# A change to a kernel

A Trainium2 kernel in raw Bass. Each change is traced through the code before it is run; then its result is given, and at the end why.

## The inputs

From the reference program:

~~~python
kernel_name = 'mk_cond_resid_d1_seqx_r4_6d75ab'
_drawn_inputs = setup_inputs
def setup_inputs(seed: int=0):
    np.random.seed(seed)
    _w = jnp.asarray
    def _rec_inputs():
        import jax
        import jax.numpy as jnp
        _rk = jax.random.key(seed)
        x = -0.000125 + 0.9999 * jax.random.normal(jax.random.fold_in(_rk, 1), (4, 512, 256), jnp.float32)
        _lenS = 512 - jax.random.randint(jax.random.fold_in(_rk, 7), (4,), 0, max(1, 512 // 4) + 1, jnp.int32)
        _lenS2 = 512 - jax.random.randint(jax.random.fold_in(_rk, 8), (4,), 0, max(1, 512 // 4) + 1, jnp.int32)
        cond_1024 = -0.00493535 + 1.00056 * jax.random.normal(jax.random.fold_in(_rk, 11), (4, 256), jnp.float32)
        return (x, cond_1024)
    x, cond_1024 = _rec_inputs()
    def _L0_cond_setup():
        import jax, jax.numpy as jnp
        import numpy as np
        D = 256
        H = 256
        N = 64
        T = 128
        def _lstm(x, h0, Wx, Wh, b):
            xW = jnp.einsum('ntd,dk->tnk', x, Wx) + b
            c0 = jnp.zeros_like(h0)
            Hdim = h0.shape[1]
            def step(carry, xw_t):
                prev_h, prev_c = carry
                a = xw_t + prev_h @ Wh
                i = jax.nn.sigmoid(a[:, 0:Hdim])
                f = jax.nn.sigmoid(a[:, Hdim:2 * Hdim])
                o = jax.nn.sigmoid(a[:, 2 * Hdim:3 * Hdim])
                g = jnp.tanh(a[:, 3 * Hdim:4 * Hdim])
                next_c = f * prev_c + i * g
                next_h = o * jnp.tanh(next_c)
                return ((next_h, next_c), next_h)
            _, hs = jax.lax.scan(step, (h0, c0), xW)
            return jnp.transpose(hs, (1, 0, 2))
        key = jax.random.key(seed)
        k1, k2, k3, k4 = jax.random.split(key, 4)
        x = jax.random.normal(k1, (N, T, D), dtype=jnp.float32)
        h0 = jax.random.normal(k2, (N, H), dtype=jnp.float32)
        Wx = jax.random.normal(k3, (D, 4 * H), dtype=jnp.float32) / np.sqrt(D)
        Wh = jax.random.normal(k4, (H, 4 * H), dtype=jnp.float32) / np.sqrt(H)
        b = jnp.zeros((4 * H,), dtype=jnp.float32)
        return {'x': x, 'h0': h0, 'Wx': Wx, 'Wh': Wh, 'b': b}
    _L0_cond_all = _L0_cond_setup()
    _L0_cond_in = {k: v for k, v in _L0_cond_all.items() if k in ('Wx', 'Wh', 'b')}
    del _L0_cond_all
    return {'x': x, 'cond_1024': cond_1024, 'L0_cond_Wx': _L0_cond_in['Wx'], 'L0_cond_Wh': _L0_cond_in['Wh'], 'L0_cond_b': _L0_cond_in['b']}
def setup_inputs(seed=0):
    import zlib
    import numpy as np
    out = dict(_drawn_inputs(seed))
    spreads = {'L0_cond_b': (0.0, 0.1)}
    factors = {}
    for name, (base, spread) in spreads.items():
        noise = np.random.default_rng([zlib.crc32(name.encode()), seed]).standard_normal(out[name].shape)
        drawn = base * np.exp(spread * noise) if base else spread * noise
        out[name] = jnp.asarray(drawn.astype(out[name].dtype))
    for name, factor in factors.items():
        out[name] = (out[name] * factor).astype(out[name].dtype)
    return out
~~~

## The kernel

This version passes the check below.

~~~python
import concourse.bass as bass
from concourse import mybir
from contextlib import ExitStack
def lstm_residual_kernel(nc: bass.Bass, x: bass.AP, cond: bass.AP, w_x: bass.AP, w_h: bass.AP, bias: bass.AP,
                         out: bass.AP):
    f32 = mybir.dt.float32
    ACT = mybir.ActivationFunctionType
    ALU = mybir.AluOpType
    N, T, D = x.shape
    Q, M, R = 4, 2, 32
    QD = M * R
    STEPS = R // N
    I, F, O, G = range(4)
    NG = w_h.shape[1] // D
    W = M * R
    BF, BA, BB, BO = range(4)
    BANKS = (BF, BA, BB, BO)
    GC = len(BANKS) * W
    AB = (BA, BB)
    CHUNKS = T // STEPS
    DMA = 16
    K = 3
    WIN = R + N
    PIECES = [(b, slice(c * GC // 2, (c + 1) * GC // 2)) for b in range(M) for c in range(2)]
    FIRST_PIECE_AT = 3
    ctx = ExitStack()
    with ctx:
        def sb(name, shape):
            return ctx.enter_context(nc.sbuf_tensor(name, shape, f32))
        def ps(name, shape):
            return ctx.enter_context(nc.psum_tensor(name, shape, f32))
        def sem(name):
            return ctx.enter_context(nc.semaphore(name))
        wx_raw = sb("wx_raw", [128, M, NG * D])
        wh_raw = sb("wh_raw", [128, M, NG * D])
        wx = sb("wx", [128, M, Q, GC])
        wh = sb("wh", [128, M, Q, GC])
        bias_raw = sb("bias_raw", [128, NG, QD])
        bias_rows = sb("bias_rows", [128, GC])
        ident = sb("ident", [128, 128])
        h0_rows = sb("h0_rows", [128, QD])
        table_probe = sb("table_probe", [128, 2])
        h0_units = sb("h0_units", [128, QD])
        x_next = sb("x_next", [128, QD])
        x_units = sb("x_units", [128, QD])
        x_here = sb("x_here", [128, QD])
        x_part = sb("x_part", [128, GC])
        tanh_f = sb("tanh_f", [128, M, N])
        tanh_o = sb("tanh_o", [128, M, N])
        half_d = sb("half_d", [128, M, N])
        scan_both = sb("scan_both", [128, M, 2 * K * N])
        scan_in = [scan_both[:, m, :] for m in range(M)]
        cell = sb("cell", [128, M, N, K])
        h_pad = sb("h_pad", [128, M, (STEPS + 1) * WIN])
        h_rows = sb("h_rows", [128, QD])
        y_rows = sb("y_rows", [128, QD])
        gates = [ps(f"gates{k}", [128, 512]) for k in BANKS]
        x_acc = ps("x_acc", [128, 512])
        turned_bank = [ps(f"turned_bank{k}", [128, 512]) for k in range(3)]
        turned = [turned_bank[k][:, 0:W] for k in (0, 1, 2)] + [turned_bank[0][:, W:2 * W]]
        tanh_c = [turned_bank[AB[m]][:, W:W + N] for m in range(M)]
        wx_loaded = [sem(f"wx_loaded{b}") for b in range(M)]
        wh_loaded = [sem(f"wh_loaded{b}") for b in range(M)]
        bias_loaded = sem("bias_loaded")
        h0_loaded = sem("h0_loaded")
        zeroed = sem("zeroed")
        ident_zeroed = sem("ident_zeroed")
        ident_made = sem("ident_made")
        wx_made = sem("wx_made")
        wh_made = sem("wh_made")
        bias_made = sem("bias_made")
        h0_turned = sem("h0_turned")
        x_next_loaded = sem("x_next_loaded")
        x_turned = sem("x_turned")
        x_here_loaded = sem("x_here_loaded")
        x_acc_done = sem("x_acc_done")
        x_part_made = sem("x_part_made")
        h_turned_back = sem("h_turned_back")
        y_made = sem("y_made")
        y_stored = sem("y_stored")
        gates_done = [sem(f"gates_done{k}") for k in BANKS]
        gates_turned = [sem(f"gates_turned{k}") for k in BANKS]
        tanh_f_done = sem("tanh_f_done")
        tanh_ig_done = [sem(f"tanh_ig_done{m}") for m in range(M)]
        kept_done = sem("kept_done")
        forgotten = sem("forgotten")
        cell_done = [sem(f"cell_done{m}") for m in range(M)]
        tanh_done = [sem(f"tanh_done{m}") for m in range(M)]
        h_done = [sem(f"h_done{m}") for m in range(M)]
        block = ctx.enter_context(nc.Block())
        def columns_of(k):
            return slice(k * W, (k + 1) * W)
        def h_at(m, t):
            at = (t % STEPS + 1) * WIN
            return h_pad[:, m, at:at + N]
        def h_stationary(m, t):
            start = STEPS * WIN if t == 0 else t * R
            return h_pad[:, m, start:start + R]
        def x_quadrant(ap, t0, q):
            return ap[:, bass.ds(t0, STEPS), q * QD:(q + 1) * QD].rearrange("n t c -> t n c")
        @block.sync
        def _(sp):
            def load_weights(raw, w, loaded):
                for b in range(M):
                    for q in range(Q):
                        at = q * QD + b * R
                        sp.dma_start(raw[q * R:(q + 1) * R, b, :], w[at:at + R, :]).then_inc(loaded[b], DMA)
            load_weights(wx_raw, w_x, wx_loaded)
            for q in range(Q):
                sp.dma_start(x_next[q * R:(q + 1) * R, :], x_quadrant(x, 0, q)).then_inc(x_next_loaded, DMA)
            load_weights(wh_raw, w_h, wh_loaded)
            def load_next(chunk):
                sp.wait_ge(x_turned, chunk)
                for q in range(Q):
                    sp.dma_start(x_next[q * R:(q + 1) * R, :],
                                 x_quadrant(x, chunk * STEPS, q)).then_inc(x_next_loaded, DMA)
            def load_here(chunk):
                for q in range(Q):
                    sp.dma_start(x_here[q * R:(q + 1) * R, :],
                                 x_quadrant(x, chunk * STEPS, q)).then_inc(x_here_loaded, DMA)
            def store(chunk):
                sp.wait_ge(y_made, chunk + 1)
                for q in range(Q):
                    sp.dma_start(x_quadrant(out, chunk * STEPS, q),
                                 y_rows[q * R:(q + 1) * R, :]).then_inc(y_stored, DMA)
                sp.wait_ge(y_stored, (chunk + 1) * (Q * DMA))
            load_next(1)
            load_here(0)
            with sp.Fori(0, CHUNKS - 2) as k:
                load_next(k + 2)
                store(k)
                load_here(k + 1)
            store(CHUNKS - 2)
            load_here(CHUNKS - 1)
            store(CHUNKS - 1)
        @block.gpsimd
        def _(pool):
            nc.gpsimd.memset(ident[:], 0.0).then_inc(ident_zeroed, 1)
            pool.wait_ge(ident_zeroed, 1)
            nc.gpsimd.affine_select(out=ident[:], in_=ident[:], compare_op=ALU.not_equal, fill=1.0, base=0,
                                    pattern=[[-1, 128]], channel_multiplier=1).then_inc(ident_made, 1)
        @block.scalar
        def _(act):
            for q in range(Q):
                act.dma_start(bias_raw[q * R:(q + 1) * R, :, :],
                              bias.rearrange("(g q c) -> q g c", g=NG, q=Q)[q:q + 1, :, :].broadcast_to(
                                  [R, NG, QD])).then_inc(bias_loaded, DMA)
            act.wait_ge(zeroed, 1)
            for q in range(Q):
                act.dma_start(h0_rows[q * R:q * R + N, :], cond[:, q * QD:(q + 1) * QD]).then_inc(h0_loaded, DMA)
            nc.scalar.activation(table_probe[:, 1:2], table_probe[:, 0:1], ACT.Tanh)
            act.wait_ge(zeroed, 2)
            def of_step(k, t):
                return turned[k].rearrange("p (g c) -> p g c", g=M)[:, :, t * N:(t + 1) * N]
            with act.Fori(0, T, STEPS) as t0:
                for t in range(STEPS):
                    now = t0 + (t + 1)
                    act.wait_ge(gates_turned[BF], now)
                    nc.scalar.activation(tanh_f[:], of_step(BF, t), ACT.Tanh).then_inc(tanh_f_done, 1)
                    for m in range(M):
                        act.wait_ge(gates_turned[AB[m]], now)
                        gap = K * N - 1
                        at = K - 1
                        ig = scan_in[m][:, at:at + 2 * gap].rearrange("p (g c) -> p g c", g=2)[:, :, 0:K * (N - 1) + 1:K]
                        nc.scalar.activation(ig, of_step(AB[m], t), ACT.Tanh).then_inc(tanh_ig_done[m], 1)
                    act.wait_ge(gates_turned[BO], now)
                    nc.scalar.activation(tanh_o[:], of_step(BO, t), ACT.Tanh)
                    for m in range(M):
                        act.wait_ge(cell_done[m], now)
                        nc.scalar.activation(tanh_c[m], cell[:, m, :, K - 1], ACT.Tanh, scale=0.5).then_inc(tanh_done[m], 1)
                    nc.scalar.activation(half_d[:], cell[:, :, :, K - 1], ACT.Copy, scale=0.5).then_inc(kept_done, 1)
        @block.vector
        def _(dve):
            def permute(made, raw, factor):
                nc.vector.tensor_scalar(made[:, :, columns_of(BF)], raw[:, F, :, :], 0.5 * factor, None, ALU.mult)
                pairs = made[:, :, BA * W:(BB + 1) * W].rearrange("p q (m g r) -> p q m g r", m=M, g=2)
                for place, (gate, half) in enumerate(((G, 1.0), (I, 0.5))):
                    nc.vector.tensor_scalar(pairs[:, :, :, place, :], raw[:, gate, :, :].rearrange("p q (m r) -> p q m r", m=M),
                                            half * factor, None, ALU.mult)
                return nc.vector.tensor_scalar(made[:, :, columns_of(BO)], raw[:, O, :, :], 0.5 * factor, None, ALU.mult)
            def permute_matrix(made, raw, b, factor, loaded):
                dve.wait_ge(loaded[b], Q * DMA)
                return permute(made[:, b, :, :], raw[:, b, :].rearrange("p (g q c) -> p g q c", g=NG, q=Q), factor)
            def make_x_part(chunk):
                dve.wait_ge(x_acc_done, chunk + 1)
                nc.vector.tensor_tensor(x_part[:], x_acc[:, 0:GC], bias_rows[:], ALU.add).then_inc(x_part_made, 1)
            nc.vector.memset(table_probe[:], 0.0)
            nc.vector.memset(h0_rows[:], 0.0).then_inc(zeroed, 1)
            nc.vector.memset(half_d[:], 0.0)
            for m in range(M):
                nc.vector.memset(scan_in[m][:, 0:K * N:K], 0.0)
                nc.vector.memset(scan_in[m][:, 1:K * N:K], 1.0)
                nc.vector.memset(scan_in[m][:, K * N:2 * K * N:K], 1.0)
            nc.vector.memset(h_pad[:], 0.0).then_inc(zeroed, 1)
            for b in range(M):
                permute_matrix(wx, wx_raw, b, 1.0, wx_loaded).then_inc(wx_made, 1)
            dve.wait_ge(x_next_loaded, Q * DMA)
            nc.vector.transpose(x_units[:], x_next[:]).then_inc(x_turned, 1)
            dve.wait_ge(bias_loaded, Q * DMA)
            permute(bias_rows[:].rearrange("p (q c) -> p q c", q=1),
                    bias_raw[:].rearrange("p g (q c) -> p g q c", q=1), 1.0).then_inc(bias_made, 1)
            permute_matrix(wh, wh_raw, 0, 0.5, wh_loaded).then_inc(wh_made, 1)
            dve.wait_ge(bias_made, 1)
            make_x_part(0)
            permute_matrix(wh, wh_raw, 1, 0.5, wh_loaded).then_inc(wh_made, 1)
            dve.wait_ge(h0_loaded, Q * DMA)
            nc.vector.transpose(h0_units[:], h0_rows[:]).then_inc(h0_turned, 1)
            dve.wait_ge(h0_turned, 1)
            for m in range(M):
                nc.vector.tensor_scalar(h_at(m, -1), h0_units[:, m * R:m * R + N],
                                        2.0, None, ALU.mult).then_inc(h_done[m], 1)
            def turn_back(chunk):
                for m in range(M):
                    dve.wait_ge(h_done[m], chunk * STEPS + (STEPS + 1))
                nc.vector.transpose(h_rows[:], h_pad[:, :, WIN:].rearrange("p m (t c) -> p m t c", c=WIN)[:, :, :, 0:N]
                                    ).then_inc(h_turned_back, 1)
            def residual(chunk):
                dve.wait_ge(h_turned_back, chunk + 1)
                dve.wait_ge(x_here_loaded, (chunk + 1) * (Q * DMA))
                nc.vector.scalar_tensor_tensor(out=y_rows[:], in0=h_rows[:], scalar=0.5, in1=x_here[:],
                                               op0=ALU.mult, op1=ALU.add).then_inc(y_made, 1)
            def step(chunk, t, first, ahead):
                now = chunk * STEPS + (t + 1)
                if not first and t == 0:
                    turn_back(chunk - 1)
                if not first and t == 1:
                    residual(chunk - 1)
                if ahead and t == 2:
                    dve.wait_ge(x_next_loaded, (chunk + 2) * (Q * DMA))
                    nc.vector.transpose(x_units[:], x_next[:]).then_inc(x_turned, 1)
                if ahead and t == STEPS - 1:
                    make_x_part(chunk + 1)
                def turn(k):
                    dve.wait_ge(gates_done[k], now)
                    nc.vector.transpose(turned[k], gates[k][:, 0:W]).then_inc(gates_turned[k], 1)
                def forget():
                    dve.wait_ge(tanh_f_done, now)
                    nc.vector.scalar_tensor_tensor(out=scan_both[:, :, K * N + K - 1:2 * K * N:K], in0=tanh_f[:], scalar=1.0,
                                                   in1=half_d[:], op0=ALU.add, op1=ALU.mult).then_inc(forgotten, 1)
                def update(m):
                    dve.wait_ge(tanh_ig_done[m], now)
                    dve.wait_ge(forgotten, now)
                    nc.vector.tensor_tensor_scan(cell[:, m, :, :].rearrange("p n k -> p (n k)"), scan_in[m][:, 0:K * N],
                                                 scan_in[m][:, K * N:2 * K * N], 0.0, ALU.mult,
                                                 ALU.add).then_inc(cell_done[m], 1)
                def hidden(m):
                    dve.wait_ge(tanh_done[m], now)
                    nc.vector.scalar_tensor_tensor(out=h_at(m, t), in0=tanh_o[:, m, :], scalar=1.0,
                                                   in1=tanh_c[m], op0=ALU.add,
                                                   op1=ALU.mult).then_inc(h_done[m], 1)
                turn(BF)
                turn(BA)
                turn(BB)
                forget()
                turn(BO)
                update(0)
                update(1)
                hidden(0)
                hidden(1)
            for t in range(STEPS):
                step(0, t, True, True)
            with dve.Fori(1, CHUNKS - 1) as k:
                for t in range(STEPS):
                    step(k, t, False, True)
            for t in range(STEPS):
                step(CHUNKS - 1, t, False, False)
            turn_back(CHUNKS - 1)
            residual(CHUNKS - 1)
        @block.tensor
        def _(pe):
            def x_product(b, columns, chunk):
                opens = (b, columns) == PIECES[0]
                if opens:
                    pe.wait_ge(x_turned, chunk + 1)
                for q in range(Q):
                    last = nc.tensor.matmul(x_acc[q * R:(q + 1) * R, columns], x_units[:, b * R:(b + 1) * R],
                                            wx[:, b, q, columns], start=opens, stop=b == M - 1,
                                            tile_position=(0, q * R), skip_group_check=True)
                if (b, columns) == PIECES[-1]:
                    last.then_inc(x_acc_done, 1)
            def inject(k):
                for q in range(Q):
                    nc.tensor.matmul(gates[k][q * R:(q + 1) * R, 0:W], ident[:, q * R:(q + 1) * R],
                                     x_part[:, columns_of(k)], start=True, stop=False,
                                     tile_position=(0, q * R), skip_group_check=True)
            def step(chunk, t, ahead):
                now = chunk * STEPS + (t + 1)
                def recur(b, k):
                    for q in range(Q):
                        last = nc.tensor.matmul(gates[k][q * R:(q + 1) * R, 0:W], h_stationary(b, t),
                                                wh[:, b, q, columns_of(k)], start=False, stop=b == M - 1,
                                                tile_position=(0, q * R), skip_group_check=True)
                    return last
                pe.wait_ge(h_done[0], now)
                recur(0, BF)
                pe.wait_ge(h_done[1], now)
                recur(1, BF).then_inc(gates_done[BF], 1)
                for k in (BA, BB, BO):
                    recur(0, k)
                    recur(1, k).then_inc(gates_done[k], 1)
                if t == STEPS - 1 and ahead:
                    pe.wait_ge(x_part_made, chunk + 2)
                    for k in BANKS:
                        pe.wait_ge(gates_turned[k], now)
                        inject(k)
                if ahead and 0 <= t - FIRST_PIECE_AT < len(PIECES):
                    x_product(*PIECES[t - FIRST_PIECE_AT], chunk + 1)
            pe.wait_ge(wx_made, M)
            for piece in PIECES:
                x_product(*piece, 0)
            pe.wait_ge(ident_made, 1)
            pe.wait_ge(zeroed, 2)
            pe.wait_ge(x_part_made, 1)
            for k in BANKS:
                inject(k)
            pe.wait_ge(wh_made, M)
            with pe.Fori(0, CHUNKS - 1) as k:
                for t in range(STEPS):
                    step(k, t, True)
            for t in range(STEPS):
                step(CHUNKS - 1, t, False)
_INS = ['x', 'cond_1024', 'L0_cond_Wx', 'L0_cond_Wh', 'L0_cond_b']
def kernel(**inputs):
    import numpy as _np
    import concourse.bacc as _bacc
    from concourse import mybir as _mybir
    from concourse.bass_utils import run_bass_kernel_spmd as _run
    nc = _bacc.Bacc("TRN2", target_bir_lowering=False, num_devices=1)
    arrays, args = {}, []
    for name in _INS:
        a = _np.ascontiguousarray(inputs[name])
        arrays[f"in_{name}_dram"] = a
        args.append(nc.dram_tensor(f"in_{name}_dram", a.shape, _mybir.dt.from_np(a.dtype), kind="ExternalInput").ap())
    shape = inputs["x"].shape
    args.append(nc.dram_tensor("out_dram", shape, _mybir.dt.float32, kind="ExternalOutput").ap())
    lstm_residual_kernel(nc, *args)
    r = _run(nc, [arrays], core_ids=[0])
    return r.results[0]["out_dram"]
~~~

## The check

Each version is built for the chip and then run in the instruction-level simulator with its race detector on. The run must end, and the outputs must be finite and agree with the reference within bounds. A version can fail by a data race, a semaphore race, a deadlock, NaN or inf, wrong values, a read of memory that it has not written, or a refusal by the build. The simulator fills memory that was never written with NaN and refuses most reads of bytes that still belong to an earlier tile.

## Change 1, to the kernel above

~~~diff
--- before.py
+++ after.py
@@ -52,6 +52,7 @@
         scan_in = [scan_both[:, m, :] for m in range(M)]
         cell = sb("cell", [128, M, N, K])
         h_pad = sb("h_pad", [128, M, (STEPS + 1) * WIN])
+        zeros = sb("zeros", [128, R])
         h_rows = sb("h_rows", [128, QD])
         y_rows = sb("y_rows", [128, QD])
         gates = [ps(f"gates{k}", [128, 512]) for k in BANKS]
@@ -187,6 +188,8 @@
             nc.vector.memset(table_probe[:], 0.0)
             nc.vector.memset(h0_rows[:], 0.0).then_inc(zeroed, 1)
             nc.vector.memset(half_d[:], 0.0)
+            nc.vector.memset(zeros[:], 0.0)
+            nc.vector.memset(x_acc[:], 0.0)
             for m in range(M):
                 nc.vector.memset(scan_in[m][:, 0:K * N:K], 0.0)
                 nc.vector.memset(scan_in[m][:, 1:K * N:K], 1.0)
@@ -283,6 +286,9 @@
                     nc.tensor.matmul(gates[k][q * R:(q + 1) * R, 0:W], ident[:, q * R:(q + 1) * R],
                                      x_part[:, columns_of(k)], start=True, stop=False,
                                      tile_position=(0, q * R), skip_group_check=True)
+            def keep_busy():
+                nc.tensor.matmul(x_acc[0:R, GC:2 * GC], zeros[:], wh[:, 0, 0, :], start=False, stop=True,
+                                 tile_position=(0, 0), skip_group_check=True)
             def step(chunk, t, ahead):
                 now = chunk * STEPS + (t + 1)
                 def recur(b, k):
@@ -298,13 +304,17 @@
                 for k in (BA, BB, BO):
                     recur(0, k)
                     recur(1, k).then_inc(gates_done[k], 1)
+                if t < STEPS - 1 or not ahead:
+                    keep_busy()
                 if t == STEPS - 1 and ahead:
                     pe.wait_ge(x_part_made, chunk + 2)
                     for k in BANKS:
                         pe.wait_ge(gates_turned[k], now)
                         inject(k)
+                    keep_busy()
                 if ahead and 0 <= t - FIRST_PIECE_AT < len(PIECES):
                     x_product(*PIECES[t - FIRST_PIECE_AT], chunk + 1)
+            pe.wait_ge(zeroed, 2)
             pe.wait_ge(wx_made, M)
             for piece in PIECES:
                 x_product(*piece, 0)
~~~

### Trace

1. The diff, hunk by hunk.
 - Hunk 1: new SBUF tensor `zeros` [128, 32] fp32, 128 bytes per partition.
 - Hunk 2: two DVE memsets, of `zeros[:]` and of `x_acc[:]` (one whole PSUM bank, 512 columns), placed between the memset of `half_d` and those of `scan_in`.
 - Hunk 3: `keep_busy()`, a matmul into `x_acc[0:32, 256:512]` with stationary `zeros` and moving `wh[:, 0, 0, :]`, `start=False`, `stop=True`, no increment.
 - Hunk 4: `keep_busy()` is called after the recurrences for `t < 7` or `not ahead`, and after the injections for `t == 7` with `ahead`; a new `pe.wait_ge(zeroed, 2)` stands before the first `x_product`.

2. Shapes. N=4, R=32, M=2, so STEPS=8, CHUNKS=64, W=64, GC=256. The output is 32 partitions by 256 columns, bytes 1024 to 2047 of a 2 KiB bank. The stationary is [128, 32] and the moving operand is [128, 256] from `wh` [128, 2, 4, 256]. 256 columns stay under 512, and output partition 0 agrees with `tile_position=(0, 0)`. Both SBUF operands start at partition 0. A DVE memset of PSUM in fp32 is a legal 4-byte write.

3. Are `zeros` and the upper half of `x_acc` written before PE uses them? Both memsets precede `nc.vector.memset(h_pad[:], 0.0).then_inc(zeroed, 1)` on DVE. `zeroed` gets 1 from `h0_rows` and 2 from `h_pad`. The Trainium skill gives VectorE a strict FIFO queue, so the second increment follows both memsets. PE's new wait stands ahead of every matmul, including the first `x_product` into the same bank, so the DVE write and the PE write are separated too. Nothing else increments `zeroed`.

4. Can that new wait stall the start? DVE reaches the `h_pad` memset with no wait before it. PE therefore gets 2 unconditionally, and the later identical wait passes at once.

5. Is `wh[:, 0, 0, :]` finite and complete? `permute` fills columns 0:64, 64:192 and 192:256. PE passes `pe.wait_ge(wh_made, M)` before the loop, and all `keep_busy` calls are inside `step`. Zero times finite weights is zero.

6. Does `keep_busy` spoil the x accumulation through the written bits? `x_product` sets `start` only for `PIECES[0]`, at t=3, which clears the bits of the whole bank for each quadrant. At t=3 `keep_busy` comes before that piece. At t=4 it finds clear bits on columns 256:512, overwrites with zero and sets those bits; afterwards it adds zero. Columns 0:256 keep their own bits, so the second half of b=0 at t=4 still overwrites and b=1 at t=5 and t=6 still adds. Before the loop, the initial opening piece has cleared the bits likewise. `stop=True` has no hardware effect according to the Trainium skill, and `skip_group_check=True` is given.

7. Can the matmul meet DVE's read of the same bank? `make_x_part` reads `x_acc[:, 0:GC]`; disjoint columns would not help, since a collision goes by bank and quadrant. Chunk 0 preload: the read ends with `x_part_made` = 1, and PE waits for 1 before entering the loop. Chunk 0, t=6: `keep_busy`, then the last piece, whose final matmul raises `x_acc_done` to 2. Matmuls complete in program order, so `keep_busy` is finished when DVE's t=7 `dve.wait_ge(x_acc_done, chunk + 1)` passes with argument chunk 1, value 2.

8. At t=7 the first branch is false because `ahead` is true. PE issues only recurrences into the gate banks, then waits `x_part_made` ≥ 2, and only later calls `keep_busy`. The read is over by then. Middle chunk 30: DVE needs `x_acc_done` 32, PE needs `x_part_made` 32; the same order holds. Chunk 62: values 64 and 64. Chunk 63 has `ahead` false: eight `keep_busy` calls, no `make_x_part` left, so no reader of the bank remains.

9. Other banks. The `turned_bank` and `gates` banks are untouched by the new matmul, and 4+1+3 tensors fill the eight banks as before. The added PE work only delays later matmuls; no DVE or ACT wait counts it.

10. Weighing: the riskiest new access is the `x_acc` write near t=6 and t=7 against `make_x_part`. `x_acc_done` closes the earlier side, and `pe.wait_ge(x_part_made, chunk + 2)` closes the later side. No fault was found, so the forecast is that the run ends with correct values.

Verdict before the run: it passes the check (chance of passing: 92 in 100).

### Result

The version passed the check. It also gave the right result on a Trainium2 chip.

## Why change 1 passed

A near version failed with a data race:

~~~text
PsumBankConflict: PSUM bank conflict (core 0): PE WRITE(x_acc) and the earlier DVE READ(x_acc) both use PSUM bank 4, partitions 0-31, and nothing orders them: the earlier instruction is DVE instruction #102 and engine PE is only synchronized with DVE instructions through #101.
Prior Instruction I-518 : DVE TensorTensor wait:S[x_acc_done]>=2 out=[dt.float32@x_part_set:[[256, 128], [1, 256]]] in=[dt.float32@x_acc_set:[[512, 128], [1, 256]], dt.float32@bias_rows_set:[[256, 128], [1, 256]]] op=AluOpType.add  update:S[x_part_made]++1
[cut]
~~~

From that version to this one:

~~~diff
--- before.py
+++ after.py
@@ -287,4 +287,7 @@
                                      x_part[:, columns_of(k)], start=True, stop=False,
                                      tile_position=(0, q * R), skip_group_check=True)
+            def keep_busy():
+                nc.tensor.matmul(x_acc[0:R, GC:2 * GC], zeros[:], wh[:, 0, 0, :], start=False, stop=True,
+                                 tile_position=(0, 0), skip_group_check=True)
             def step(chunk, t, ahead):
                 now = chunk * STEPS + (t + 1)
@@ -302,6 +305,6 @@
                     recur(0, k)
                     recur(1, k).then_inc(gates_done[k], 1)
-                nc.tensor.matmul(x_acc[0:R, GC:2 * GC], zeros[:],
-                                 wh[:, 0, 0, :], start=False, stop=True, tile_position=(0, 0), skip_group_check=True)
+                if t < STEPS - 1 or not ahead:
+                    keep_busy()
                 if t == STEPS - 1 and ahead:
                     pe.wait_ge(x_part_made, chunk + 2)
@@ -309,4 +312,5 @@
                         pe.wait_ge(gates_turned[k], now)
                         inject(k)
+                    keep_busy()
                 if ahead and 0 <= t - FIRST_PIECE_AT < len(PIECES):
                     x_product(*PIECES[t - FIRST_PIECE_AT], chunk + 1)
~~~

The riskiest access is the new matmul into `x_acc` beside DVE's read in `make_x_part`. The write takes columns 256:512 and the read columns 0:256, but both lie in one bank, and the rule, from the Trainium skill's PSUM page and the message alike, goes by bank and partitions, not by columns.

In chunk 0 at t=7 DVE waits for `x_acc_done` at 2, reads the bank and increments `x_part_made`. The near version issued its matmul right after the recurrences of every step, so at t=7 it stood before `pe.wait_ge(x_part_made, chunk + 2)`. The message names that pair: PE WRITE(x_acc) against the read that waits `S[x_acc_done]>=2`, in bank 4, partitions 0-31, with PE synchronized only through DVE #101 while the read is #102.

Here `if t < STEPS - 1 or not ahead:` skips that place, and the t=7 call stands after the wait and the injections. At t=6 `keep_busy()` precedes the last piece, whose final matmul carries the `x_acc_done` increment; matmuls complete in program order, so the read cannot start early. Chunk 63 has no later read.

The values hold too: zero weights add zero, and only `PIECES[0]` at t=3 clears the written bits, before the other pieces. The version also gave the right result on a chip.

The trace in hindsight. The forecast was right. Steps 7 and 8 decided it: `x_acc_done` raised to 2 behind the t=6 matmul, and `x_part_made` waited to 2 before the t=7 one; the values 32 for chunk 30 and 64 for chunk 62 recount correctly. Step 3 rests partly on the strict FIFO of VectorE for the completion of the two memsets before `zeroed` reaches 2; the page states queue order there, and the checker's pass reports no race on those bytes. The right values agree with step 6, that the sums in columns 0:256 are not spoiled; columns 256:512 are never read, so the pass does not test them.

To carry over. When an extra matmul is added to a PSUM bank and quadrant that another engine reads, place every issue of it, on each loop trip, before the matmul whose increment that read waits on or after a wait on that read; disjoint columns of the bank do not separate the two.
